# Embedding index arithmetic recast as fused vector instructions, with the category load and index work split by batch tile

A Trainium2 kernel in raw Bass, reviewed for correctness before it was run.

## The reference

~~~python
import numpy as np
import jax
import jax.numpy as jnp
def _softmax(x, axis=-1):
    return jax.nn.softmax(x, axis=axis)
def _gelu(x):
    return jax.nn.gelu(x, approximate=True)
def _silu(x):
    return jax.nn.silu(x)
def _sigmoid(x):
    return jax.nn.sigmoid(x)
def _layernorm(x, axis=-1, eps=1e-05):
    m = jnp.mean(x, axis=axis, keepdims=True)
    v = jnp.var(x, axis=axis, keepdims=True)
    return (x - m) / jnp.sqrt(v + eps)
def _scatter_add(tgt, idx, src, axis=0):
    return tgt.at[idx].add(src)
def _segment_sum(src, seg, n):
    return jax.ops.segment_sum(src, seg, n)
kernel_name = 'mk_rec_standalone_d1_rec_r8_c0e6f3'
def setup_inputs(seed: int=0):
    np.random.seed(seed)
    _w = jnp.asarray
    def _rec_inputs():
        import jax
        import jax.numpy as jnp
        _rk = jax.random.key(seed)
        r_num = -0.000520686 + 1.00062 * jax.random.normal(jax.random.fold_in(_rk, 1), (512, 256), jnp.float32)
        r_cat = jnp.stack([jax.random.randint(jax.random.fold_in(jax.random.fold_in(_rk, 2), 0), (512,), 19, 199963, jnp.int32), jax.random.randint(jax.random.fold_in(jax.random.fold_in(_rk, 2), 1), (512,), 7, 199982, jnp.int32), jax.random.randint(jax.random.fold_in(jax.random.fold_in(_rk, 2), 2), (512,), 0, 199989, jnp.int32), jax.random.randint(jax.random.fold_in(jax.random.fold_in(_rk, 2), 3), (512,), 43, 199994, jnp.int32), jax.random.randint(jax.random.fold_in(jax.random.fold_in(_rk, 2), 4), (512,), 20, 24999, jnp.int32), jax.random.randint(jax.random.fold_in(jax.random.fold_in(_rk, 2), 5), (512,), 12, 199986, jnp.int32), jax.random.randint(jax.random.fold_in(jax.random.fold_in(_rk, 2), 6), (512,), 2, 199999, jnp.int32), jax.random.randint(jax.random.fold_in(jax.random.fold_in(_rk, 2), 7), (512,), 35, 199995, jnp.int32), jax.random.randint(jax.random.fold_in(jax.random.fold_in(_rk, 2), 8), (512,), 4, 199954, jnp.int32), jax.random.randint(jax.random.fold_in(jax.random.fold_in(_rk, 2), 9), (512,), 3, 199986, jnp.int32), jax.random.randint(jax.random.fold_in(jax.random.fold_in(_rk, 2), 10), (512,), 15, 24997, jnp.int32), jax.random.randint(jax.random.fold_in(jax.random.fold_in(_rk, 2), 11), (512,), 15, 199973, jnp.int32), jax.random.randint(jax.random.fold_in(jax.random.fold_in(_rk, 2), 12), (512,), 12, 199989, jnp.int32), jax.random.randint(jax.random.fold_in(jax.random.fold_in(_rk, 2), 13), (512,), 59, 199989, jnp.int32), jax.random.randint(jax.random.fold_in(jax.random.fold_in(_rk, 2), 14), (512,), 2, 199959, jnp.int32), jax.random.randint(jax.random.fold_in(jax.random.fold_in(_rk, 2), 15), (512,), 23, 199981, jnp.int32), jax.random.randint(jax.random.fold_in(jax.random.fold_in(_rk, 2), 16), (512,), 0, 199998, jnp.int32), jax.random.randint(jax.random.fold_in(jax.random.fold_in(_rk, 2), 17), (512,), 13, 199983, jnp.int32), jax.random.randint(jax.random.fold_in(jax.random.fold_in(_rk, 2), 18), (512,), 48, 199980, jnp.int32), jax.random.randint(jax.random.fold_in(jax.random.fold_in(_rk, 2), 19), (512,), 18, 199993, jnp.int32), jax.random.randint(jax.random.fold_in(jax.random.fold_in(_rk, 2), 20), (512,), 0, 199995, jnp.int32), jax.random.randint(jax.random.fold_in(jax.random.fold_in(_rk, 2), 21), (512,), 1, 199990, jnp.int32), jax.random.randint(jax.random.fold_in(jax.random.fold_in(_rk, 2), 22), (512,), 25, 24998, jnp.int32), jax.random.randint(jax.random.fold_in(jax.random.fold_in(_rk, 2), 23), (512,), 4, 199965, jnp.int32), jax.random.randint(jax.random.fold_in(jax.random.fold_in(_rk, 2), 24), (512,), 6, 199998, jnp.int32), jax.random.randint(jax.random.fold_in(jax.random.fold_in(_rk, 2), 25), (512,), 2, 199972, jnp.int32)], axis=1)
        return (r_num, r_cat)
    r_num, r_cat = _rec_inputs()
    def _L0_rec_setup():
        import jax, jax.numpy as jnp
        import numpy as np
        B = 1024
        NUM = 256
        F = 26
        V = 25000
        E = 64
        P = 128
        BOT = [NUM, 512, 256, 128]
        N = F + 1
        _TRIU = np.triu_indices(N, k=1)
        INTER = len(_TRIU[0])
        TOP = [NUM + INTER, 512, 256, 1]
        def _leaky(x):
            return jnp.where(x > 0, x, 0.01 * x)
        def _mlp_params(key, dims, scale=0.02):
            out = []
            for i, (a, b) in enumerate(zip(dims[:-1], dims[1:])):
                k = jax.random.fold_in(key, i)
                out.append((jax.random.normal(k, (a, b), dtype=jnp.float32) * scale, jnp.zeros((b,), dtype=jnp.float32)))
            return out
        def _forward(num, cat, tables, proj_w, proj_b, bot, top):
            x = num
            for w, b in bot:
                x = _leaky(x @ w + b)
            emb = jax.vmap(lambda t, i: t[i], in_axes=(0, 1))(tables, cat)
            sp = jnp.einsum('fbe,fep->fbp', emb, proj_w) + proj_b[:, None, :]
            feats = jnp.concatenate([x[None], sp], axis=0).transpose(1, 0, 2)
            dots = jnp.einsum('bne,bme->bnm', feats, feats)
            inter = dots[:, _TRIU[0], _TRIU[1]]
            out = jnp.concatenate([inter, num], axis=1)
            for w, b in top[:-1]:
                out = _leaky(out @ w + b)
            w, b = top[-1]
            out = jax.nn.sigmoid(out @ w + b)
            return out.squeeze(1)
        key = jax.random.key(seed)
        k = jax.random.split(key, 6)
        num = jax.random.normal(k[0], (B, NUM), dtype=jnp.float32)
        cat = jax.random.randint(k[1], (B, F), 0, V)
        tables = jax.random.normal(k[2], (F, V, E), dtype=jnp.float32) * 0.02
        proj_w = jax.random.normal(k[3], (F, E, P), dtype=jnp.float32) * 0.02
        proj_b = jnp.zeros((F, P), dtype=jnp.float32)
        bot = _mlp_params(k[4], BOT)
        top = _mlp_params(k[5], TOP)
        d = dict(num=num, cat=cat, tables=tables, proj_w=proj_w, proj_b=proj_b)
        for i, (w, b) in enumerate(bot):
            d[f'bot_w{i}'] = w
            d[f'bot_b{i}'] = b
        for i, (w, b) in enumerate(top):
            d[f'top_w{i}'] = w
            d[f'top_b{i}'] = b
        return d
    _L0_rec_all = _L0_rec_setup()
    _L0_rec_in = {k: v for k, v in _L0_rec_all.items() if k in ('tables', 'proj_w', 'proj_b', 'bot_w0', 'bot_b0', 'bot_w1', 'bot_b1', 'bot_w2', 'bot_b2', 'top_w0', 'top_b0', 'top_w1', 'top_b1', 'top_w2', 'top_b2')}
    del _L0_rec_all
    return {'r_num': r_num, 'r_cat': r_cat, 'L0_rec_tables': _L0_rec_in['tables'], 'L0_rec_proj_w': _L0_rec_in['proj_w'], 'L0_rec_proj_b': _L0_rec_in['proj_b'], 'L0_rec_bot_w0': _L0_rec_in['bot_w0'], 'L0_rec_bot_b0': _L0_rec_in['bot_b0'], 'L0_rec_bot_w1': _L0_rec_in['bot_w1'], 'L0_rec_bot_b1': _L0_rec_in['bot_b1'], 'L0_rec_bot_w2': _L0_rec_in['bot_w2'], 'L0_rec_bot_b2': _L0_rec_in['bot_b2'], 'L0_rec_top_w0': _L0_rec_in['top_w0'], 'L0_rec_top_b0': _L0_rec_in['top_b0'], 'L0_rec_top_w1': _L0_rec_in['top_w1'], 'L0_rec_top_b1': _L0_rec_in['top_b1'], 'L0_rec_top_w2': _L0_rec_in['top_w2'], 'L0_rec_top_b2': _L0_rec_in['top_b2']}
def reference(r_num, r_cat, L0_rec_tables, L0_rec_proj_w, L0_rec_proj_b, L0_rec_bot_w0, L0_rec_bot_b0, L0_rec_bot_w1, L0_rec_bot_b1, L0_rec_bot_w2, L0_rec_bot_b2, L0_rec_top_w0, L0_rec_top_b0, L0_rec_top_w1, L0_rec_top_b1, L0_rec_top_w2, L0_rec_top_b2):
    import jax
    import jax.numpy as jnp
    def _L0_rec_ref(num, cat, tables, proj_w, proj_b, bot_w0, bot_b0, bot_w1, bot_b1, bot_w2, bot_b2, top_w0, top_b0, top_w1, top_b1, top_w2, top_b2):
        import jax, jax.numpy as jnp
        import numpy as np
        B = 1024
        NUM = 256
        F = 26
        V = 25000
        E = 64
        P = 128
        BOT = [NUM, 512, 256, 128]
        N = F + 1
        _TRIU = np.triu_indices(N, k=1)
        INTER = len(_TRIU[0])
        TOP = [NUM + INTER, 512, 256, 1]
        def _leaky(x):
            return jnp.where(x > 0, x, 0.01 * x)
        def _mlp_params(key, dims, scale=0.02):
            out = []
            for i, (a, b) in enumerate(zip(dims[:-1], dims[1:])):
                k = jax.random.fold_in(key, i)
                out.append((jax.random.normal(k, (a, b), dtype=jnp.float32) * scale, jnp.zeros((b,), dtype=jnp.float32)))
            return out
        def _forward(num, cat, tables, proj_w, proj_b, bot, top):
            x = num
            for w, b in bot:
                x = _leaky(x @ w + b)
            emb = jax.vmap(lambda t, i: t[i], in_axes=(0, 1))(tables, cat)
            sp = jnp.einsum('fbe,fep->fbp', emb, proj_w) + proj_b[:, None, :]
            feats = jnp.concatenate([x[None], sp], axis=0).transpose(1, 0, 2)
            dots = jnp.einsum('bne,bme->bnm', feats, feats)
            inter = dots[:, _TRIU[0], _TRIU[1]]
            out = jnp.concatenate([inter, num], axis=1)
            for w, b in top[:-1]:
                out = _leaky(out @ w + b)
            w, b = top[-1]
            out = jax.nn.sigmoid(out @ w + b)
            return out.squeeze(1)
        bot = [(bot_w0, bot_b0), (bot_w1, bot_b1), (bot_w2, bot_b2)]
        top = [(top_w0, top_b0), (top_w1, top_b1), (top_w2, top_b2)]
        return _forward(num, cat, tables, proj_w, proj_b, bot, top)
    y = _L0_rec_ref(r_num, r_cat, L0_rec_tables, L0_rec_proj_w, L0_rec_proj_b, L0_rec_bot_w0, L0_rec_bot_b0, L0_rec_bot_w1, L0_rec_bot_b1, L0_rec_bot_w2, L0_rec_bot_b2, L0_rec_top_w0, L0_rec_top_b0, L0_rec_top_w1, L0_rec_top_b1, L0_rec_top_w2, L0_rec_top_b2)
    return y
_drawn_inputs = setup_inputs
def setup_inputs(seed=0):
    import zlib
    import numpy as np
    out = dict(_drawn_inputs(seed))
    spreads = {'L0_rec_proj_b': (0.0, 0.8),
     'L0_rec_bot_b0': (0.0, 0.8),
     'L0_rec_bot_b1': (0.0, 0.8),
     'L0_rec_bot_b2': (0.0, 0.8),
     'L0_rec_top_b0': (0.0, 2.0),
     'L0_rec_top_b1': (0.0, 2.0)}
    factors = {'r_num': 6.123,
     'L0_rec_tables': 8.0,
     'L0_rec_proj_w': 8.0,
     'L0_rec_bot_w0': 8.0,
     'L0_rec_bot_w1': 8.0,
     'L0_rec_bot_w2': 8.0,
     'L0_rec_top_w0': 5.958,
     'L0_rec_top_w1': 5.481,
     'L0_rec_top_w2': 3.76}
    for name, (base, spread) in spreads.items():
        noise = np.random.default_rng([zlib.crc32(name.encode()), seed]).standard_normal(out[name].shape)
        drawn = base * np.exp(spread * noise) if base else spread * noise
        out[name] = jnp.asarray(drawn.astype(out[name].dtype))
    for name, factor in factors.items():
        out[name] = (out[name] * factor).astype(out[name].dtype)
    return out
~~~

## The kernel before

This version passed the check below.

~~~python
import concourse.bass as bass
from concourse import mybir
from contextlib import ExitStack
def recommender_kernel(
    nc: bass.Bass,
    r_num: bass.AP,
    r_cat: bass.AP,
    tables: bass.AP,
    proj_w: bass.AP,
    proj_b: bass.AP,
    bot_w0: bass.AP,
    bot_b0: bass.AP,
    bot_w1: bass.AP,
    bot_b1: bass.AP,
    bot_w2: bass.AP,
    bot_b2: bass.AP,
    top_w0: bass.AP,
    top_b0: bass.AP,
    top_w1: bass.AP,
    top_b1: bass.AP,
    top_w2: bass.AP,
    top_b2: bass.AP,
    out: bass.AP,
):
    fp32 = mybir.dt.float32
    i32 = mybir.dt.int32
    u32 = mybir.dt.uint32
    ALU = mybir.AluOpType
    ACT = mybir.ActivationFunctionType
    P = 128
    BATCH, NUM = r_num.shape
    NF, VOCAB, EMB = tables.shape
    TILES = BATCH // P
    PAIRS = NF // 2
    FEATS = NF + 1
    SLOTS = 32
    QUAD = P // SLOTS
    QUADS = P // QUAD
    GROUP = 4
    GROUPS = QUADS // GROUP
    BANKS = 3
    INTER = FEATS * (FEATS - 1) // 2
    CHUNKS = []
    n = 0
    while n < FEATS - 1:
        ms = FEATS - 1 - n
        ns = min(P // ms, FEATS - 1 - n)
        CHUNKS.append((n, ns, ms))
        n += ns
    NUMC = NUM // P
    H0, H1, H2 = bot_w0.shape[1], bot_w1.shape[1], bot_w2.shape[1]
    G0, G1 = top_w0.shape[1], top_w1.shape[1]
    LEAK = 0.01
    BOT = (H0 + H1 + H2) // P
    TOP0, TOP1 = G0 // P, G1 // P
    TOP = 5
    def chunks_before(block):
        if block <= BOT:
            return block
        t, i = divmod(block - BOT, TOP)
        return BOT + (TOP0 + TOP1 + 1) * t + (0, 2, 4, 5, 6)[i]
    SPLIT = 5
    WHOLE = PAIRS - SPLIT
    STEPS = [(t, j, None) for t in range(TILES) for j in range(PAIRS if t < TILES - 1 else WHOLE)]
    STEPS += [(TILES - 1, j, h) for h in range(2) for j in range(WHOLE, PAIRS)]
    def steps_done(t, group=None):
        if t < TILES - 1:
            return PAIRS * (t + 1)
        return len(STEPS) - (SPLIT if group < GROUPS // 2 else 0)
    def whole_plan(t):
        u = t - 1
        plan = {1: (("dots", u, 0),), 2: (("dots", u, 1), ("dots", u, 2)), 3: (("dots", u, 3),),
                4: (("dots", u, 4), ("dots", u, 5)), 5: (("dots", u, 6), ("dots", u, 7)),
                6: (("numbers", u, 0),), 7: (("numbers", u, 1),), 8: (("top0", u, 0), ("top0", u, 1)),
                9: (("top0", u, 2),), 10: (("top0", u, 3),), 11: (("top1", u, 0), ("top1", u, 1)),
                12: (("logit", u, 0),)}
        if t == TILES - 2:
            plan[12] += (("numbers", t, 0),)
        return plan
    def last_plan(t):
        u = t - 1
        return {0: (("dots", u, 0),), 1: (("dots", u, 1), ("dots", u, 2)),
                2: (("dots", u, 3), ("dots", u, 4)), 3: (("dots", u, 5), ("dots", u, 6)), 4: (("dots", u, 7),),
                5: (("numbers", u, 1),), 6: (("top0", u, 0), ("top0", u, 1)), 7: (("top0", u, 2),),
                8: (("top0", u, 3),), 10: (("top1", u, 0),), 11: (("top1", u, 1),),
                14: (("dots", t, 0),), 15: (("dots", t, 1),), 16: (("dots", t, 2),)}
    PLANS = [{}] + [whole_plan(t) for t in range(1, TILES - 1)] + [last_plan(TILES - 1)]
    OWN = 3
    def behind(k):
        t = STEPS[k][0]
        return PLANS[t].get(k - PAIRS * t, ())
    def row(n, m):
        return n * (FEATS - 1) - n * (n - 1) // 2 + m - n - 1
    COLUMNS, at = {}, 0
    for name, count in (("proj", NF), ("bot0", H0 // P), ("bot1", H1 // P), ("bot2", H2 // P),
                        ("top0", TOP0), ("top1", TOP1), ("last", TOP1)):
        COLUMNS[name] = slice(at, at + count)
        at += count
    NCOL = at
    table_rows = tables.rearrange("f v e -> (f v) e")
    with ExitStack() as ctx:
        def sb(name, shape, dt=fp32):
            return ctx.enter_context(nc.sbuf_tensor(name, shape, dt))
        def pb(name, shape):
            return ctx.enter_context(nc.psum_tensor(name, shape, fp32))
        def sem(name):
            return ctx.enter_context(nc.semaphore(name))
        cat = sb("cat", [P, TILES, NF], i32)
        first_row = sb("first_row", [P, NF], i32)
        wrap = sb("wrap", [P, TILES, NF])
        wrapped = sb("wrapped", [P, TILES, NF])
        clamped = sb("clamped", [P, TILES, NF])
        index = sb("index", [P, TILES, NF], i32)
        cat_split = sb("cat_split", [P, 2, 2 * SPLIT], i32)
        wrap_split = sb("wrap_split", [P, 2, 2 * SPLIT])
        wrapped_split = sb("wrapped_split", [P, 2, 2 * SPLIT])
        clamped_split = sb("clamped_split", [P, 2, 2 * SPLIT])
        index_split = sb("index_split", [P, 2, SPLIT], i32)
        ident = sb("ident", [P, P])
        num = sb("num", [P, TILES, NUM])
        numT = sb("numT", [P, NUMC, BATCH])
        wp = sb("wp", [P, NF, P])
        wp_odd = sb("wp_odd", [EMB, SPLIT, P])
        wb0 = sb("wb0", [P, NUMC, H0])
        wb1 = sb("wb1", [P, H0 // P, H1])
        wb2 = sb("wb2", [P, H1 // P, H2])
        rows = sb("rows", [NCOL, P])
        cols = sb("cols", [P, NCOL])
        bt2 = sb("bt2", [1, 1])
        wt0 = sb("wt0", [P, len(CHUNKS), G0])
        wt0n = sb("wt0n", [P, NUMC, G0])
        wt1 = sb("wt1", [P, G0 // P, G1])
        hb0 = sb("hb0", [P, H0 // P, BATCH])
        hb1 = sb("hb1", [P, H1 // P, BATCH])
        xbot = sb("xbot", [P, BATCH])
        emb = sb("emb", [P, NF, EMB])
        emb_split = sb("emb_split", [P, 2 * SPLIT, EMB])
        embT = sb("embT", [P, 2, P])
        feats = [sb(f"feats{i}", [P, P, SLOTS]) for i in range(2)]
        dots = sb("dots", [SLOTS, FEATS, P])
        inter = sb("inter", [P, len(CHUNKS), P])
        ht0 = sb("ht0", [P, G0 // P, P])
        ht1 = sb("ht1", [P, G1 // P, P])
        bot_pre = sb("bot_pre", [P, 2, BATCH])
        top0_pre = sb("top0_pre", [P, G0 // P, P])
        top1_pre = sb("top1_pre", [P, G1 // P, P])
        score = sb("score", [1, BATCH])
        ps_t = pb("ps_t", [P, 4, P])[:, 0, :]
        ps_p = [pb(f"ps_p{i}", [P, 4, P])[:, 0:2, :] for i in range(2)]
        ps_g = [pb(f"ps_g{i}", [P, GROUP, P]) for i in range(BANKS)]
        ps_h = [pb(f"ps_h{i}", [P, 512]) for i in range(2)]
        cat_loaded = sem("cat_loaded")
        first_ready = sem("first_ready")
        index_step = sem("index_step")
        index_ready = sem("index_ready")
        split_loaded = sem("split_loaded")
        split_step = sem("split_step")
        split_ready = sem("split_ready")
        num_loaded = sem("num_loaded")
        bot0_loaded = sem("bot0_loaded")
        bot1_loaded = sem("bot1_loaded")
        bot2_loaded = sem("bot2_loaded")
        rows_loaded = sem("rows_loaded")
        proj_loaded = sem("proj_loaded")
        odd_loaded = sem("odd_loaded")
        top0_loaded = sem("top0_loaded")
        top1_loaded = sem("top1_loaded")
        top2_loaded = sem("top2_loaded")
        ident_zeroed = sem("ident_zeroed")
        ident_ready = sem("ident_ready")
        wp_padded_low = sem("wp_padded_low")
        wp_padded_high = sem("wp_padded_high")
        wt0_zeroed = sem("wt0_zeroed")
        feats_padded = sem("feats_padded")
        cols_transposed = sem("cols_transposed")
        cols_placed = sem("cols_placed")
        gathered = [sem(f"gathered{j}") for j in range(PAIRS)]
        gathered_split = [sem(f"gathered_split{u}") for u in range(2 * SPLIT)]
        num_transposed = sem("num_transposed")
        num_placed = sem("num_placed")
        hidden_done = sem("hidden_done")
        hidden_read = sem("hidden_read")
        bot_placed = sem("bot_placed")
        emb_transposed = sem("emb_transposed")
        emb_placed = sem("emb_placed")
        projected = sem("projected")
        feats_placed = sem("feats_placed")
        x_placed = sem("x_placed")
        dots_done = sem("dots_done")
        dots_by_dve = sem("dots_by_dve")
        dots_by_act = sem("dots_by_act")
        relaid = [sem(f"relaid{c}") for c in range(len(CHUNKS))]
        top0_placed = sem("top0_placed")
        top1_placed = sem("top1_placed")
        stored = sem("stored")
        block = ctx.enter_context(nc.Block())
        def by_sample(t):
            return feats[t % 2][:].rearrange("p (q g) n -> p g q n", g=QUAD)
        def dots_block(t, group, g):
            src = ps_g[(GROUPS * t + group) % BANKS][SLOTS * g:SLOTS * g + SLOTS, :, FEATS * g:FEATS * g + FEATS]
            q0 = QUADS * g + GROUP * group
            return dots[:, :, q0:q0 + GROUP], src.rearrange("n q m -> n m q")
        @block.sync
        def _(sp):
            sp.dma_start(cat[:], r_cat.rearrange("(t p) f -> p t f", p=P)).then_inc(cat_loaded, 16)
            for name, vec in (("bot0", bot_b0), ("proj", proj_b), ("bot1", bot_b1), ("bot2", bot_b2),
                              ("top0", top_b0), ("top1", top_b1), ("last", top_w2)):
                if name == "last":
                    vec = vec.rearrange("(c p) o -> c (p o)", p=P)
                elif name != "proj":
                    vec = vec.rearrange("(c p) -> c p", p=P)
                sp.dma_start(rows[COLUMNS[name], :], vec).then_inc(rows_loaded, 16)
            even_odd = proj_w.rearrange("(j two) e p -> two e j p", two=2)
            wp_pairs = wp[:].rearrange("q (j two) p -> q j two p", two=2)
            for half in range(2):
                sp.dma_start(wp_pairs[EMB * half:EMB * half + EMB, :, half, :],
                             even_odd[half]).then_inc(proj_loaded, 16)
            sp.dma_start(wb1[:], bot_w1.rearrange("(c p) h -> p c h", p=P)).then_inc(bot1_loaded, 16)
            sp.dma_start(wb2[:], bot_w2.rearrange("(c p) h -> p c h", p=P)).then_inc(bot2_loaded, 16)
            sp.wait_ge(gathered[1], 32)
            sp.dma_start(bt2[:], top_b2.rearrange("(p c) -> p c", p=1)).then_inc(top2_loaded, 16)
            sp.dma_start(wt0n[:], top_w0[INTER:INTER + NUM, :].rearrange("(c p) h -> p c h", p=P)
                         ).then_inc(top0_loaded, 16)
            sp.wait_ge(wt0_zeroed, 1)
            for c, (first, ns, ms) in enumerate(CHUNKS):
                for n in range(first, first + ns):
                    part, count = ms * (n - first) + n - first, FEATS - 1 - n
                    sp.dma_start(wt0[part:part + count, c, :], top_w0[row(n, n + 1):row(n, n + 1) + count, :]
                                 ).then_inc(top0_loaded, 16)
            sp.dma_start(wt1[:], top_w1.rearrange("(c p) h -> p c h", p=P)).then_inc(top1_loaded, 16)
            sp.dma_start(wp_odd[:], even_odd[1][:, WHOLE:PAIRS, :]).then_inc(odd_loaded, 16)
            halves = r_cat[P * (TILES - 1):BATCH, 2 * WHOLE:NF].rearrange("(g h q) f -> h g q f", g=QUAD, h=2)
            for feature in range(2):
                for half in range(2):
                    sp.dma_start(cat_split[P // 2 * feature:P // 2 * feature + P // 2, half, :],
                                 halves[half]).then_inc(split_loaded, 16)
            for t in range(TILES):
                sp.wait_ge(dots_by_dve, 2 * GROUPS * (t + 1))
                sp.wait_ge(dots_by_act, 2 * GROUPS * (t + 1))
                if t > 0:
                    sp.wait_ge(hidden_done, BOT + TOP * (t - 1) + 2)
                for c, (n, ns, ms) in enumerate(CHUNKS):
                    sp.dma_start(inter[0:ns * ms, c, :], dots[n:n + ns, n + 1:FEATS, :]).then_inc(relaid[c], 16)
            sp.wait_ge(hidden_read, chunks_before(BOT + TOP * TILES))
            sp.dma_start(out.rearrange("(o b) -> o b", o=1), score[:]).then_inc(stored, 16)
            sp.wait_ge(stored, 16)
        @block.gpsimd
        def _(pool):
            nc.gpsimd.iota(first_row[:], [[VOCAB, NF]], base=0, channel_multiplier=0).then_inc(first_ready, 1)
            nc.gpsimd.memset(ident[:], 0.0).then_inc(ident_zeroed, 1)
            pool.wait_ge(ident_zeroed, 1)
            nc.gpsimd.affine_select(out=ident[:], in_=ident[:], compare_op=ALU.not_equal, fill=1.0, base=0,
                                    pattern=[[-1, P]], channel_multiplier=1).then_inc(ident_ready, 1)
            wp_pairs = wp[:].rearrange("q (j two) p -> q j two p", two=2)
            pool.wait_ge(ident_ready, 1)
            nc.gpsimd.memset(wp_pairs[EMB:P, :, 0, :], 0.0).then_inc(wp_padded_low, 1)
            pool.wait_ge(wp_padded_low, 1)
            pool.wait_ge(index_ready, 1)
            for t, j, half in STEPS:
                if half is None:
                    if t > 0:
                        pool.wait_ge(emb_transposed, PAIRS * (t - 1) + j + 1)
                    for f in (2 * j, 2 * j + 1):
                        nc.gpsimd.indirect_dma_start(
                            emb[:, f, :], None, table_rows,
                            bass.IndirectOffsetOnAxis(ap=index[:, t, f:f + 1].bitcast(u32), axis=0),
                        ).then_inc(gathered[j], 16)
                else:
                    i = j - WHOLE
                    u = SPLIT * half + i
                    if u == 0:
                        pool.wait_ge(split_ready, 2)
                    nc.gpsimd.indirect_dma_start(
                        emb_split[:, u, :], None, table_rows,
                        bass.IndirectOffsetOnAxis(ap=index_split[:, half, i:i + 1].bitcast(u32), axis=0),
                    ).then_inc(gathered_split[u], 16)
        @block.scalar
        def _(act):
            act.dma_start(num[:], r_num.rearrange("(t p) c -> p t c", p=P)).then_inc(num_loaded, 16)
            act.dma_start(wb0[:], bot_w0.rearrange("(c p) h -> p c h", p=P)).then_inc(bot0_loaded, 16)
            def bias(name, h):
                return cols[:, COLUMNS[name].start + h:COLUMNS[name].start + h + 1]
            def add_bias(dst, src, column):
                return nc.scalar.activation(dst, src, ACT.Identity, bias=column)
            def bottom(i, name, h):
                act.wait_ge(hidden_done, i + 1)
                if i >= 2:
                    act.wait_ge(bot_placed, i - 1)
                add_bias(bot_pre[:, i % 2, :], ps_h[i % 2][:], bias(name, h)).then_inc(hidden_read, 1)
            def place_x(t):
                if t >= 2:
                    act.wait_ge(dots_done, GROUPS * (t - 1))
                nc.scalar.copy(by_sample(t)[:, :, :, 0],
                               xbot[:, P * t:P * t + P].rearrange("p (g q) -> p g q", g=QUAD)).then_inc(x_placed, 1)
            def place_emb(k):
                act.wait_ge(emb_transposed, k + 1)
                if k >= 2:
                    act.wait_ge(projected, k - 1)
                rows_k = P if STEPS[k][2] is None else EMB
                nc.scalar.copy(embT[0:rows_k, k % 2, :], ps_t[0:rows_k, :]).then_inc(emb_placed, 1)
            def place_dots(t, group):
                act.wait_ge(dots_done, GROUPS * t + group + 1)
                if group == 0 and t > 0:
                    for c in range(len(CHUNKS)):
                        act.wait_ge(relaid[c], 16 * t)
                for g in (2, 3):
                    dst, src = dots_block(t, group, g)
                    nc.scalar.copy(dst, src).then_inc(dots_by_act, 1)
            def top0(t, half):
                block = BOT + TOP * t + half
                act.wait_ge(hidden_done, block + 1)
                if t > 0 and half == 0:
                    act.wait_ge(top0_placed, TOP0 * t)
                for i in range(2):
                    h = 2 * half + i
                    add_bias(top0_pre[:, h, :], ps_h[block % 2][:, P * i:P * i + P], bias("top0", h)
                             ).then_inc(hidden_read, 1)
            def top1(t, h):
                block = BOT + TOP * t + 2 + h
                act.wait_ge(hidden_done, block + 1)
                if t > 0 and h == 0:
                    act.wait_ge(top1_placed, TOP1 * t)
                add_bias(top1_pre[:, h, :], ps_h[block % 2][:, 0:P], bias("top1", h)).then_inc(hidden_read, 1)
            def top2(t):
                block = BOT + TOP * t + 4
                act.wait_ge(hidden_done, block + 1)
                if t == 0:
                    act.wait_ge(top2_loaded, 16)
                nc.scalar.activation(score[0:1, P * t:P * t + P], ps_h[block % 2][0:1, 0:P], ACT.Sigmoid,
                                     bias=bt2[:]).then_inc(hidden_read, 1)
            nc.scalar.preload_act_table_set("sigmoid_and_others")
            act.wait_ge(cols_placed, 1)
            for h in range(H0 // P):
                bottom(h, "bot0", h)
            for k, (t, j, half) in enumerate(STEPS):
                if t > 0 and k == PAIRS * t:
                    place_x(t)
                place_emb(k)
                if k in (2, 4):
                    h = k // 2 - 1
                    bottom(H0 // P + h, "bot1", h)
                if k == 5:
                    bottom(H0 // P + H1 // P, "bot2", 0)
                    act.wait_ge(bot_placed, BOT)
                    place_x(0)
                for what, u, i in behind(k):
                    if what == "logit":
                        top2(u)
                    if what == "dots":
                        place_dots(u, i)
                    if what == "top0" and i == len(CHUNKS) - 1:
                        top0(u, 0)
                        top0(u, 1)
                    if what == "top1":
                        top1(u, i)
            for group in range(OWN, GROUPS):
                place_dots(TILES - 1, group)
            top2(TILES - 2)
            for half in range(2):
                top0(TILES - 1, half)
            for h in range(TOP1):
                top1(TILES - 1, h)
            top2(TILES - 1)
        @block.vector
        def _(dve):
            dve.wait_ge(cat_loaded, 16)
            nc.vector.tensor_scalar(wrap[:], cat[:], 0.0, float(VOCAB), ALU.is_lt, ALU.mult).then_inc(index_step, 1)
            dve.wait_ge(index_step, 1)
            nc.vector.tensor_tensor(wrapped[:], wrap[:], cat[:], ALU.add).then_inc(index_step, 1)
            dve.wait_ge(index_step, 2)
            nc.vector.tensor_scalar(clamped[:], wrapped[:], float(VOCAB - 1), 0.0, ALU.min, ALU.max
                                    ).then_inc(index_step, 1)
            dve.wait_ge(index_step, 3)
            dve.wait_ge(first_ready, 1)
            nc.vector.tensor_tensor(index[:], clamped[:], first_row[:].unsqueeze(1).broadcast_to([P, TILES, NF]),
                                    ALU.add).then_inc(index_ready, 1)
            wp_pairs = wp[:].rearrange("q (j two) p -> q j two p", two=2)
            nc.vector.memset(wp_pairs[0:EMB, :, 1, :], 0.0).then_inc(wp_padded_high, 1)
            dve.wait_ge(cols_transposed, 1)
            nc.vector.tensor_copy(cols[:], ps_t[:, 0:NCOL]).then_inc(cols_placed, 1)
            for c in range(NUMC):
                dve.wait_ge(num_transposed, c + 1)
                nc.vector.tensor_copy(numT[:, c, :], ps_g[c][:].rearrange("p q b -> p (q b)")).then_inc(num_placed, 1)
            nc.vector.memset(wt0[:], 0.0).then_inc(wt0_zeroed, 1)
            def split_indices():
                dve.wait_ge(split_loaded, 64)
                nc.vector.tensor_scalar(wrap_split[:], cat_split[:], 0.0, float(VOCAB), ALU.is_lt, ALU.mult
                                        ).then_inc(split_step, 1)
                dve.wait_ge(split_step, 1)
                nc.vector.tensor_tensor(wrapped_split[:], wrap_split[:], cat_split[:], ALU.add
                                        ).then_inc(split_step, 1)
                dve.wait_ge(split_step, 2)
                nc.vector.tensor_scalar(clamped_split[:], wrapped_split[:], float(VOCAB - 1), 0.0, ALU.min, ALU.max
                                        ).then_inc(split_step, 1)
                dve.wait_ge(split_step, 3)
                for f in range(2):
                    part = slice(P // 2 * f, P // 2 * f + P // 2)
                    nc.vector.tensor_tensor(
                        index_split[part], clamped_split[part, :, f:2 * SPLIT:2],
                        first_row[part, 2 * WHOLE + f:NF:2].unsqueeze(1).broadcast_to([P // 2, 2, SPLIT]),
                        ALU.add).then_inc(split_ready, 1)
            def place_feats(k):
                t, j, half = STEPS[k]
                dve.wait_ge(projected, k + 1)
                if t >= 2 and k == PAIRS * t:
                    dve.wait_ge(dots_done, GROUPS * (t - 1))
                qs = slice(0, QUADS) if half is None else slice(QUADS // 2 * half, QUADS // 2 * (half + 1))
                count = qs.stop - qs.start
                nc.vector.tensor_tensor(
                    by_sample(t)[:, :, qs, 2 * j + 1:2 * j + 3],
                    ps_p[k % 2][:, :, 0:QUAD * count].rearrange("p f (g q) -> p g q f", g=QUAD),
                    cols[:, 2 * j:2 * j + 2].unsqueeze(1).unsqueeze(1).broadcast_to([P, QUAD, count, 2]),
                    ALU.add).then_inc(feats_placed, 1)
            def place_dots(t, group):
                dve.wait_ge(dots_done, GROUPS * t + group + 1)
                if group == 0 and t > 0:
                    for c in range(len(CHUNKS)):
                        dve.wait_ge(relaid[c], 16 * t)
                for g in (0, 1):
                    dst, src = dots_block(t, group, g)
                    nc.vector.tensor_copy(dst, src).then_inc(dots_by_dve, 1)
            def leaky(dst, pre):
                return nc.vector.scalar_tensor_tensor(out=dst, in0=pre, scalar=LEAK, in1=pre,
                                                      op0=ALU.mult, op1=ALU.max)
            def bottom(i, dst):
                dve.wait_ge(hidden_read, i + 1)
                leaky(dst, bot_pre[:, i % 2, :]).then_inc(bot_placed, 1)
            def top0(t, half):
                if t > 0 and half == 0:
                    dve.wait_ge(hidden_done, BOT + TOP * (t - 1) + 4)
                for h in (2 * half, 2 * half + 1):
                    dve.wait_ge(hidden_read, chunks_before(BOT + TOP * t) + h + 1)
                    leaky(ht0[:, h, :], top0_pre[:, h, :]).then_inc(top0_placed, 1)
            def top1(t, h):
                if t > 0 and h == 0:
                    dve.wait_ge(hidden_done, BOT + TOP * t)
                dve.wait_ge(hidden_read, chunks_before(BOT + TOP * t + 2 + h) + 1)
                leaky(ht1[:, h, :], top1_pre[:, h, :]).then_inc(top1_placed, 1)
            for h in range(H0 // P):
                bottom(h, hb0[:, h, :])
            for buf in feats:
                last = nc.vector.memset(buf[:, :, FEATS:SLOTS], 0.0)
            last.then_inc(feats_padded, 1)
            dve.wait_ge(cols_placed, 1)
            for k, (t, j, half) in enumerate(STEPS):
                if k > 0:
                    place_feats(k - 1)
                if k in (2, 4):
                    h = k // 2 - 1
                    bottom(H0 // P + h, hb1[:, h, :])
                if k == 5:
                    bottom(H0 // P + H1 // P, xbot[:])
                if k == PAIRS - 1:
                    split_indices()
                for what, u, i in behind(k):
                    if what == "dots":
                        place_dots(u, i)
                    if what == "top0" and i == len(CHUNKS) - 1:
                        top0(u, 0)
                        top0(u, 1)
                    if what == "top1":
                        top1(u, i)
            place_feats(len(STEPS) - 1)
            for group in range(OWN, GROUPS):
                place_dots(TILES - 1, group)
            for half in range(2):
                top0(TILES - 1, half)
            for h in range(TOP1):
                top1(TILES - 1, h)
        @block.tensor
        def _(pe):
            def transpose_pair(k):
                t, j, half = STEPS[k]
                if half is None:
                    pe.wait_ge(gathered[j], 32 * (t + 1))
                    rows_k, src = P, emb[:, 2 * j:2 * j + 2, :].rearrange("p f e -> p (f e)")
                else:
                    u = SPLIT * half + j - WHOLE
                    pe.wait_ge(gathered_split[u], 16)
                    rows_k, src = EMB, emb_split[:, u, :]
                if k > 0:
                    pe.wait_ge(emb_placed, k)
                nc.tensor.transpose(ps_t[0:rows_k, :], src, ident[:]).then_inc(emb_transposed, 1)
            def project_pair(k):
                t, j, half = STEPS[k]
                pe.wait_ge(emb_placed, k + 1)
                if k >= 2:
                    pe.wait_ge(feats_placed, k - 1)
                if half == 0 and j == WHOLE:
                    pe.wait_ge(odd_loaded, 16)
                for f in range(2):
                    if half is None:
                        last = nc.tensor.matmul(ps_p[k % 2][:, f, :], wp[:, 2 * j + f, :], embT[:, k % 2, :],
                                                start=True, stop=True)
                    else:
                        weights = wp[0:EMB, 2 * j, :] if f == 0 else wp_odd[:, j - WHOLE, :]
                        last = nc.tensor.matmul(ps_p[k % 2][:, f, 0:P // 2], weights,
                                                embT[0:EMB, k % 2, P // 2 * f:P // 2 * f + P // 2],
                                                start=True, stop=True)
                last.then_inc(projected, 1)
            def free_bank(block):
                if block >= 2:
                    pe.wait_ge(hidden_read, chunks_before(block - 1))
            def bottom(i, w, h, x, start, stop):
                chunks = w.shape[1]
                for c in range(start, stop):
                    last = nc.tensor.matmul(ps_h[i % 2][:], w[:, c, P * h:P * h + P], x[:, c, :],
                                            start=(c == 0), stop=(c == chunks - 1))
                if stop == chunks:
                    last.then_inc(hidden_done, 1)
            def dot_group(t, group):
                buf = feats[t % 2]
                bank = GROUPS * t + group
                if group in (0, GROUPS // 2):
                    pe.wait_ge(feats_placed, steps_done(t, group))
                    pe.wait_ge(x_placed, t + 1)
                if bank >= BANKS:
                    pe.wait_ge(dots_by_dve, 2 * (bank - BANKS + 1))
                    pe.wait_ge(dots_by_act, 2 * (bank - BANKS + 1))
                for q in range(GROUP):
                    pos = QUAD * (GROUP * group + q)
                    four = buf[:, pos:pos + QUAD, :]
                    last = nc.tensor.matmul(ps_g[bank % BANKS][:, q, 0:QUAD * FEATS],
                                            four.rearrange("p g n -> p (g n)"), four[:, :, 0:FEATS],
                                            start=True, stop=True)
                last.then_inc(dots_done, 1)
            def top0_num(t, half):
                block = BOT + TOP * t + half
                free_bank(block)
                for i in range(2):
                    cs = slice(P * (2 * half + i), P * (2 * half + i) + P)
                    for c in range(NUMC):
                        nc.tensor.matmul(ps_h[block % 2][:, P * i:P * i + P], wt0n[:, c, cs],
                                         numT[:, c, P * t:P * t + P], start=(i == 0 and c == 0), stop=False)
            def top0(t, chunk):
                _, ns, ms = CHUNKS[chunk]
                pe.wait_ge(relaid[chunk], 16 * (t + 1))
                for h in range(TOP0):
                    block = BOT + TOP * t + h // 2
                    done = h % 2 == 1 and chunk == len(CHUNKS) - 1
                    last = nc.tensor.matmul(ps_h[block % 2][:, P * (h % 2):P * (h % 2) + P],
                                            wt0[0:ns * ms, chunk, P * h:P * h + P],
                                            inter[0:ns * ms, chunk, :], start=False, stop=done)
                    if done:
                        last.then_inc(hidden_done, 1)
            def top1(t, h):
                block = BOT + TOP * t + 2 + h
                free_bank(block)
                for c in range(TOP0):
                    if h == 0:
                        pe.wait_ge(top0_placed, TOP0 * t + c + 1)
                    last = nc.tensor.matmul(ps_h[block % 2][:, 0:P], wt1[:, c, P * h:P * h + P], ht0[:, c, :],
                                            start=(c == 0), stop=(c == TOP0 - 1))
                last.then_inc(hidden_done, 1)
            def top2(t):
                block = BOT + TOP * t + 4
                free_bank(block)
                for c in range(TOP1):
                    pe.wait_ge(top1_placed, TOP1 * t + c + 1)
                    at = COLUMNS["last"].start + c
                    last = nc.tensor.matmul(ps_h[block % 2][0:1, 0:P], cols[:, at:at + 1], ht1[:, c, :],
                                            start=(c == 0), stop=(c == TOP1 - 1))
                last.then_inc(hidden_done, 1)
            pe.wait_ge(ident_ready, 1)
            pe.wait_ge(num_loaded, 16)
            for c in range(NUMC):
                for t in range(TILES):
                    last = nc.tensor.transpose(ps_g[c][:, t, :], num[:, t, P * c:P * c + P], ident[:])
                last.then_inc(num_transposed, 1)
            pe.wait_ge(rows_loaded, 16 * len(COLUMNS))
            nc.tensor.transpose(ps_t[:, 0:NCOL], rows[:], ident[0:NCOL, 0:NCOL]).then_inc(cols_transposed, 1)
            pe.wait_ge(num_placed, NUMC)
            pe.wait_ge(bot0_loaded, 16)
            for h in range(H0 // P):
                free_bank(h)
                bottom(h, wb0, h, numT, 0, NUMC)
            pe.wait_ge(cols_placed, 1)
            for k, (t, j, half) in enumerate(STEPS):
                transpose_pair(k)
                if k == 1:
                    pe.wait_ge(proj_loaded, 32)
                    pe.wait_ge(wp_padded_low, 1)
                    pe.wait_ge(wp_padded_high, 1)
                if k > 0:
                    project_pair(k - 1)
                if k == 1:
                    pe.wait_ge(bot1_loaded, 16)
                    pe.wait_ge(bot_placed, H0 // P)
                if 1 <= k <= 4:
                    h, part = (k - 1) // 2, (k - 1) % 2
                    if part == 0:
                        free_bank(H0 // P + h)
                    bottom(H0 // P + h, wb1, h, hb0, 2 * part, 2 * part + 2)
                if k == 5:
                    pe.wait_ge(bot2_loaded, 16)
                    pe.wait_ge(bot_placed, H0 // P + H1 // P)
                    free_bank(H0 // P + H1 // P)
                    bottom(H0 // P + H1 // P, wb2, 0, hb1, 0, H1 // P)
                    pe.wait_ge(feats_padded, 1)
                for what, u, i in behind(k):
                    if what == "logit":
                        top2(u)
                    if what == "dots":
                        dot_group(u, i)
                    if what == "numbers":
                        if u == 0 and i == 0:
                            pe.wait_ge(top0_loaded, 16 * FEATS)
                            pe.wait_ge(top1_loaded, 16)
                        top0_num(u, i)
                    if what == "top0":
                        top0(u, i)
                    if what == "top1":
                        top1(u, i)
            project_pair(len(STEPS) - 1)
            for group in range(OWN, GROUPS):
                dot_group(TILES - 1, group)
            top2(TILES - 2)
            for half in range(2):
                top0_num(TILES - 1, half)
            for chunk in range(len(CHUNKS)):
                top0(TILES - 1, chunk)
            for h in range(TOP1):
                top1(TILES - 1, h)
            top2(TILES - 1)
_INS = ["r_num", "r_cat", "L0_rec_tables", "L0_rec_proj_w", "L0_rec_proj_b",
        "L0_rec_bot_w0", "L0_rec_bot_b0", "L0_rec_bot_w1", "L0_rec_bot_b1", "L0_rec_bot_w2", "L0_rec_bot_b2",
        "L0_rec_top_w0", "L0_rec_top_b0", "L0_rec_top_w1", "L0_rec_top_b1", "L0_rec_top_w2", "L0_rec_top_b2"]
def kernel(**inputs):
    import numpy as _np
    import concourse.bacc as _bacc
    from concourse import mybir as _mybir
    from concourse.bass_utils import run_bass_kernel_spmd as _run
    nc = _bacc.Bacc("TRN2", target_bir_lowering=False, num_devices=1)
    arrays, args = {}, []
    for name in _INS:
        a = _np.ascontiguousarray(inputs[name])
        arrays[f"in_{name}_dram"] = a
        args.append(nc.dram_tensor(f"in_{name}_dram", a.shape, _mybir.dt.from_np(a.dtype), kind="ExternalInput").ap())
    batch = arrays["in_r_num_dram"].shape[0]
    args.append(nc.dram_tensor("out_0_dram", (batch,), _mybir.dt.float32, kind="ExternalOutput").ap())
    recommender_kernel(nc, *args)
    r = _run(nc, [arrays], core_ids=[0])
    return r.results[0]["out_0_dram"]
~~~

## The change

The first gathers should start sooner, so tile 0's categories are loaded by a small DMA of their own and their row indices are computed first. The remaining tiles' categories arrive on a second DMA, and their indices are computed inside the step loop together with the indices of the split tail. Wrap, clamp and table offset now take three vector instructions instead of four: a compare-and-scale, a fused max and add, and a fused min and add. The two clamped buffers and one semaphore go away.

~~~diff
--- before.py
+++ after.py
@@ -108,14 +108,12 @@
         cat = sb("cat", [P, TILES, NF], i32)
         first_row = sb("first_row", [P, NF], i32)
         wrap = sb("wrap", [P, TILES, NF])
         wrapped = sb("wrapped", [P, TILES, NF])
-        clamped = sb("clamped", [P, TILES, NF])
         index = sb("index", [P, TILES, NF], i32)
         cat_split = sb("cat_split", [P, 2, 2 * SPLIT], i32)
         wrap_split = sb("wrap_split", [P, 2, 2 * SPLIT])
         wrapped_split = sb("wrapped_split", [P, 2, 2 * SPLIT])
-        clamped_split = sb("clamped_split", [P, 2, 2 * SPLIT])
         index_split = sb("index_split", [P, 2, SPLIT], i32)
         ident = sb("ident", [P, P])
         num = sb("num", [P, TILES, NUM])
         numT = sb("numT", [P, NUMC, BATCH])
@@ -149,13 +147,13 @@
         ps_p = [pb(f"ps_p{i}", [P, 4, P])[:, 0:2, :] for i in range(2)]
         ps_g = [pb(f"ps_g{i}", [P, GROUP, P]) for i in range(BANKS)]
         ps_h = [pb(f"ps_h{i}", [P, 512]) for i in range(2)]
         cat_loaded = sem("cat_loaded")
+        later_cat_loaded = sem("later_cat_loaded")
         first_ready = sem("first_ready")
         index_step = sem("index_step")
         index_ready = sem("index_ready")
         split_loaded = sem("split_loaded")
-        split_step = sem("split_step")
         split_ready = sem("split_ready")
         num_loaded = sem("num_loaded")
         bot0_loaded = sem("bot0_loaded")
         bot1_loaded = sem("bot1_loaded")
@@ -201,16 +199,18 @@
             q0 = QUADS * g + GROUP * group
             return dots[:, :, q0:q0 + GROUP], src.rearrange("n q m -> n m q")
         @block.sync
         def _(sp):
-            sp.dma_start(cat[:], r_cat.rearrange("(t p) f -> p t f", p=P)).then_inc(cat_loaded, 16)
+            sp.dma_start(cat[:, 0, :], r_cat[0:P, :]).then_inc(cat_loaded, 16)
             for name, vec in (("bot0", bot_b0), ("proj", proj_b), ("bot1", bot_b1), ("bot2", bot_b2),
                               ("top0", top_b0), ("top1", top_b1), ("last", top_w2)):
                 if name == "last":
                     vec = vec.rearrange("(c p) o -> c (p o)", p=P)
                 elif name != "proj":
                     vec = vec.rearrange("(c p) -> c p", p=P)
                 sp.dma_start(rows[COLUMNS[name], :], vec).then_inc(rows_loaded, 16)
+            sp.dma_start(cat[:, 1:TILES, :], r_cat[P:BATCH, :].rearrange("(t p) f -> p t f", p=P)
+                         ).then_inc(later_cat_loaded, 16)
             even_odd = proj_w.rearrange("(j two) e p -> two e j p", two=2)
             wp_pairs = wp[:].rearrange("q (j two) p -> q j two p", two=2)
             for half in range(2):
                 sp.dma_start(wp_pairs[EMB * half:EMB * half + EMB, :, half, :],
@@ -254,11 +254,12 @@
             wp_pairs = wp[:].rearrange("q (j two) p -> q j two p", two=2)
             pool.wait_ge(ident_ready, 1)
             nc.gpsimd.memset(wp_pairs[EMB:P, :, 0, :], 0.0).then_inc(wp_padded_low, 1)
             pool.wait_ge(wp_padded_low, 1)
-            pool.wait_ge(index_ready, 1)
             for t, j, half in STEPS:
                 if half is None:
+                    if j == 0 and t < 2:
+                        pool.wait_ge(index_ready, t + 1)
                     if t > 0:
                         pool.wait_ge(emb_transposed, PAIRS * (t - 1) + j + 1)
                     for f in (2 * j, 2 * j + 1):
                         nc.gpsimd.indirect_dma_start(
@@ -362,44 +363,41 @@
                 top1(TILES - 1, h)
             top2(TILES - 1)
         @block.vector
         def _(dve):
+            def wrap_index(part, into, wraps, cats):
+                nc.vector.tensor_scalar(wraps, cats, 0.0, float(VOCAB), ALU.is_lt, ALU.mult).then_inc(index_step, 1)
+                dve.wait_ge(index_step, 2 * part + 1)
+                nc.vector.scalar_tensor_tensor(out=into, in0=cats, scalar=-float(VOCAB), in1=wraps,
+                                               op0=ALU.max, op1=ALU.add).then_inc(index_step, 1)
+                dve.wait_ge(index_step, 2 * part + 2)
+            def finish_index(into, within, first):
+                return nc.vector.scalar_tensor_tensor(out=into, in0=within, scalar=float(VOCAB - 1), in1=first,
+                                                      op0=ALU.min, op1=ALU.add)
             dve.wait_ge(cat_loaded, 16)
-            nc.vector.tensor_scalar(wrap[:], cat[:], 0.0, float(VOCAB), ALU.is_lt, ALU.mult).then_inc(index_step, 1)
-            dve.wait_ge(index_step, 1)
-            nc.vector.tensor_tensor(wrapped[:], wrap[:], cat[:], ALU.add).then_inc(index_step, 1)
-            dve.wait_ge(index_step, 2)
-            nc.vector.tensor_scalar(clamped[:], wrapped[:], float(VOCAB - 1), 0.0, ALU.min, ALU.max
-                                    ).then_inc(index_step, 1)
-            dve.wait_ge(index_step, 3)
+            wrap_index(0, wrapped[:, 0, :], wrap[:, 0, :], cat[:, 0, :])
             dve.wait_ge(first_ready, 1)
-            nc.vector.tensor_tensor(index[:], clamped[:], first_row[:].unsqueeze(1).broadcast_to([P, TILES, NF]),
-                                    ALU.add).then_inc(index_ready, 1)
+            finish_index(index[:, 0, :], wrapped[:, 0, :], first_row[:]).then_inc(index_ready, 1)
             wp_pairs = wp[:].rearrange("q (j two) p -> q j two p", two=2)
             nc.vector.memset(wp_pairs[0:EMB, :, 1, :], 0.0).then_inc(wp_padded_high, 1)
             dve.wait_ge(cols_transposed, 1)
             nc.vector.tensor_copy(cols[:], ps_t[:, 0:NCOL]).then_inc(cols_placed, 1)
             for c in range(NUMC):
                 dve.wait_ge(num_transposed, c + 1)
                 nc.vector.tensor_copy(numT[:, c, :], ps_g[c][:].rearrange("p q b -> p (q b)")).then_inc(num_placed, 1)
             nc.vector.memset(wt0[:], 0.0).then_inc(wt0_zeroed, 1)
-            def split_indices():
+            def later_indices():
+                dve.wait_ge(later_cat_loaded, 16)
+                wrap_index(1, wrapped[:, 1:TILES, :], wrap[:, 1:TILES, :], cat[:, 1:TILES, :])
+                finish_index(index[:, 1:TILES, :], wrapped[:, 1:TILES, :],
+                             first_row[:].unsqueeze(1).broadcast_to([P, TILES - 1, NF])).then_inc(index_ready, 1)
                 dve.wait_ge(split_loaded, 64)
-                nc.vector.tensor_scalar(wrap_split[:], cat_split[:], 0.0, float(VOCAB), ALU.is_lt, ALU.mult
-                                        ).then_inc(split_step, 1)
-                dve.wait_ge(split_step, 1)
-                nc.vector.tensor_tensor(wrapped_split[:], wrap_split[:], cat_split[:], ALU.add
-                                        ).then_inc(split_step, 1)
-                dve.wait_ge(split_step, 2)
-                nc.vector.tensor_scalar(clamped_split[:], wrapped_split[:], float(VOCAB - 1), 0.0, ALU.min, ALU.max
-                                        ).then_inc(split_step, 1)
-                dve.wait_ge(split_step, 3)
+                wrap_index(2, wrapped_split[:], wrap_split[:], cat_split[:])
                 for f in range(2):
                     part = slice(P // 2 * f, P // 2 * f + P // 2)
-                    nc.vector.tensor_tensor(
-                        index_split[part], clamped_split[part, :, f:2 * SPLIT:2],
-                        first_row[part, 2 * WHOLE + f:NF:2].unsqueeze(1).broadcast_to([P // 2, 2, SPLIT]),
-                        ALU.add).then_inc(split_ready, 1)
+                    finish_index(index_split[part], wrapped_split[part, :, f:2 * SPLIT:2],
+                                 first_row[part, 2 * WHOLE + f:NF:2].unsqueeze(1).broadcast_to([P // 2, 2, SPLIT])
+                                 ).then_inc(split_ready, 1)
             def place_feats(k):
                 t, j, half = STEPS[k]
                 dve.wait_ge(projected, k + 1)
                 if t >= 2 and k == PAIRS * t:
@@ -449,10 +447,10 @@
                     h = k // 2 - 1
                     bottom(H0 // P + h, hb1[:, h, :])
                 if k == 5:
                     bottom(H0 // P + H1 // P, xbot[:])
-                if k == PAIRS - 1:
-                    split_indices()
+                if k == WHOLE:
+                    later_indices()
                 for what, u, i in behind(k):
                     if what == "dots":
                         place_dots(u, i)
                     if what == "top0" and i == len(CHUNKS) - 1:
~~~

## The check

The check is the build for the chip, then a run in the instruction-level simulator with its race detector on. The run must end, and the outputs must be finite and agree with the reference within bounds. The ways it can end:

A. it passes
B. a data race: two accesses to the same memory (SBUF, PSUM or DRAM) that nothing orders, a PSUM bank conflict among them
C. a semaphore race: a wait that different increments can meet, or an increment or clear that is not ordered with a wait and can change what the wait sees
D. deadlock or hang: instructions wait on each other for ever, whether the build finds the cycle, the simulator stops, or the run times out
E. NaN or inf turns up in an output or on the way
F. wrong values: finite, but they differ from the reference by more than the check allows
G. a read of memory that was never written or still holds another tile's data, or an access out of bounds
H. the build refuses the kernel: no space, an operand or instruction that the hardware rules do not allow, or a check of the builder such as low-precision accumulation
I. the chip stops the program with an error

## The review, before the run

Shapes: BATCH 512, TILES 4, NF 26, PAIRS 13, SPLIT 5, WHOLE 8, VOCAB 25000.

**`index`, DVE to Pool.** DVE writes `index[:, 0, :]` and raises `index_ready` to 1. `later_indices` then writes `index[:, 1:TILES, :]` and raises it to 2. Pool's `if j == 0 and t < 2: pool.wait_ge(index_ready, t + 1)` waits for 1 before the tile 0 gathers and for 2 before tile 1. Tiles 2 and 3 follow in Pool program order. Tile 0 gathers may still be reading their offsets during the later write. They touch bytes 0 to 103 of each partition row, and the write touches 104 to 415, so nothing overlaps. Both increments come from DVE in order, so the wait for 1 cannot be met by the second increment alone.

**`cat`.** The two DMAs write disjoint slices and increment different semaphores, `cat_loaded` and `later_cat_loaded`. Each has one increment of 16 and one wait for 16. DVE may read `cat[:, 0, :]` while the second DMA lands, on different bytes.

**`index_step`.** Each `wrap_index` adds 2. The waits are 1, 2 for part 0, then 3, 4, then 5, 6. Only DVE increments or waits. The wait for `2 * part + 1` orders `wraps` before its reader. The wait for `2 * part + 2` orders `into` before `finish_index`, so no same-engine read-after-write relies on program order.

**Split tail.** `split_loaded` gets four DMAs of 16 against a wait for 64. `split_ready` gets two increments against Pool's wait for 2. `cat_split` to `wrapped_split` to `index_split` is ordered as above. The odd half keeps outputs and both inputs at partition 64.

**Deadlock.** `later_indices` moved to `k == WHOLE`, which is 8, and Pool now needs it before tile 1.
- DVE reaches k = 8 after `place_feats(7)`, which needs the projection of step 7 and hence only tile 0 gathers. Pool has issued all 26 of those before its second wait.
- `later_cat_loaded` comes from a DMA that SP issues before any wait.
- `split_loaded` sits behind SP's waits on `gathered[1]` and `wt0_zeroed`. The first needs a tile 0 gather; the second comes from a DVE memset before the loop.
- Neither depends on DVE passing step 8. PE can run ahead only until `feats_placed` holds it, which is a stall and not a cycle.

**Numerics.** For a non-negative category, `wraps` is 0, the max with -25000 leaves the value, and the min with 24999 clamps it. For a negative one, max(cat, -25000) + 25000 lies in [0, 24999], equal to the old wrap followed by both clamps. The largest index is 25·25000 + 24999 = 649999. It is well below 2^24, the limit of exact integers in the fp32 datapath that the Trainium skill's VectorE page gives, so the int32 result is exact.

**Operand rules.** This deserves the least trust. `scalar_tensor_tensor` was used before only on fp32 data; it now takes int32 `cats` with fp32 `wraps`, and fp32 `within` with int32 `first`, writing int32. The old `tensor_tensor` calls mixed the same dtypes, and the old `tensor_scalar` took int32 with float immediates, so conversion on load should cover this. No call needs more than two free dimensions: `[3, 26]` with a zero-step broadcast, or `[2, 5]` with strides. Input shapes match outputs, and all SBUF inputs of each call start on the same partition.

**Uninitialised reads.** All four tiles of `cat` and `index` are covered by 0 and 1:TILES. `first_row` is guarded by `first_ready` before its first use.

**Space and names.** Two SBUF tensors are dropped; one semaphore is removed and one added. No use of `clamped`, `clamped_split` or `split_step` remains. PSUM banks and matmul groups are untouched.

Chances: A 93%, B 1.5%, C 1%, D 1%, E 0.3%, F 1%, G 0.5%, H 1.5%, I 0.2%.

Forecast: A

## The result

The version passed the check.

## Which parts matter

Each of these was run through the same check:

- the change without its part at lines 157 to 205 (from `split_step = sem("split_step")`) of the kernel before: failed with a data race ("RaceCondition: Single-core race (core 0) / WRITE(cat) without proper synchronization with prior op WRITE(cat) that updates cat_loaded to 16, but this WRITE only waited on cat_loaded >= 0. Both are SDMA packets (numbered per (queue, engine) ring, over the whole run, in the order their producers registered them): prior is packets on HWDGE queue of SP (qSPDynamicHW) engines 0,1,2,3,4,5,6,7,8,9,10,11,12,13,14,15 (#0 on engine 0); current is packets on HWDGE queue of SP (qSPDynamicHW) engines 0,1,2,3,4,5,6,7,8,9,10,11,12,13,14,15 (#8 on engine 0): same ring (")

## Why

The change passes because each new handover has its own slice of memory and a semaphore count that only the right increment can reach. One part was tested by leaving it out. The rest is read from the code.

**The two loads of `cat`.** The first DMA writes `cat[:, 0, :]` and raises `cat_loaded`. The second writes `cat[:, 1:TILES, :]` and raises `later_cat_loaded`. No wait stands between the two on SP, so only their disjoint slices keep them apart.

The run without the part at lines 157 to 205 decides this. There the first DMA still wrote `cat[:]`, and the new second DMA wrote tiles 1 to 3 again. The detector reported "WRITE(cat) without proper synchronization with prior op WRITE(cat) that updates cat_loaded to 16". Its packet numbers #0 and #8 fit the seven bias and weight row loads that stand between the two DMAs. Both DMAs carried the same data from `r_cat`, and both were on SP's queue, yet neither fact ordered them. The Trainium skill's page on DMA says the same: sharing an engine or queue does not order two DMAs.

**`index` between DVE and Pool.** DVE writes tile 0 and raises `index_ready` to 1, then writes tiles 1 to 3 and raises it to 2. Pool runs `pool.wait_ge(index_ready, t + 1)` at the first pair of tiles 0 and 1, and later tiles follow in program order. Waiting for 1 only once would let tile 1 gathers read offsets not yet written (not run).

**`index_step`.** The three calls of `wrap_index` add two each, and the waits `2 * part + 1` and `2 * part + 2` count 1 to 6. With waits of 1 and 2 in every call, the second and third calls would not wait for their own writes (not run).

**The place of `later_indices`.** It stands at `k == WHOLE`, step 8, after `place_feats(7)`. PE produces that projection after `transpose_pair(8)`, which still needs only tile 0 gathers. The last safe step is 12. At step 13 there would be a cycle (not run):
- On PE, `transpose_pair(13)` comes before `project_pair(12)`, and it waits for tile 1's gather.
- On Pool, `index_ready` at 2 is awaited before that gather is issued.
- On DVE, `place_feats(12)` comes before `later_indices`, and it waits for PE's `project_pair(12)`.

PE would wait for Pool, Pool for DVE, and DVE for PE.

**The arithmetic.** A non-negative category has `wraps` 0, passes the max with -25000 unchanged, and is capped at 24999 by the min. A negative one becomes max(cat, -25000) + 25000, which lies in 0 to 24999, so the dropped lower clamp is not needed. The largest row is 649999, well below 2^24.

The drawn categories are never negative, since every lower bound in `randint` is 0 or more. The check therefore exercises the upper clamp heavily and the negative branch not at all. That branch rests on the algebra alone. No run shows whether the change saves time.

## On a chip

The simulator pass does not show on silicon that `scalar_tensor_tensor` with mixed int32 and fp32 inputs and an int32 output gives these row numbers; the Trainium skill's VectorE page says only that integers are converted to fp32 and are exact below 2^24, which the values here respect. Whether the first gathers really start earlier on a chip rests on nothing shown.

## The review in hindsight

The forecast was right. The step that the left-out run bears out is in the line on `cat`: "The two DMAs write disjoint slices". With the first DMA still writing the whole buffer, the check failed on exactly that pair of writes.

The deadlock step also holds: it followed `place_feats(7)` back to tile 0 gathers only. It did not say how far the call could move. PE's order of `transpose_pair(k)` before `project_pair(k - 1)` sets the limit at step 12.

There is one real gap. The numerics paragraph works out both signs but does not mention that `setup_inputs` draws no negative category. A pass could therefore confirm only the non-negative half of that paragraph.

The place given the least trust, the operand types of `scalar_tensor_tensor`, caused no failure in this check.

## What to carry to other kernels

When one load is split in two, check that the first was really narrowed: an overlapping write from the same queue with the same data is still reported as a race. Give each DMA in flight its own completion semaphore, or wait for the total of all the DMAs that share one, as `split_loaded` does with four DMAs of 16 and a wait for 64, because on a shared one the later DMA's increments can help meet a wait meant for the earlier alone. Where one engine raises a semaphore in order, as with `index_ready`, check the counted value of each wait. Check that every reader waits for the part it reads. When integer arithmetic is refolded, check which branches the drawn inputs reach, and keep the values below 2^24 on VectorE.
